# A change to a kernel

A Trainium2 kernel in raw Bass. Each change is traced through the code before it is run; then its result is given, and at the end why.

## The inputs

The reference program's inputs, by name, type and shape:

~~~text
x: float32 [50000, 64]
src: int32 [25000]
dst: int32 [25000]
edge_attr_16: float32 [25000, 16]
edge_attr_3: float32 [25000, 3]
edge_type_8: int32 [25000]
node_type_2: int32 [50000]
L0_gnn_W: float32 [4, 16, 64]
L0_gnn_W_edge: float32 [4, 16, 16]
L0_gnn_a: float32 [4, 48]
L0_gnn_ln_scale: float32 [64]
L0_gnn_ln_bias: float32 [64]
L1_gnn_We1: float32 [129, 64]
L1_gnn_be1: float32 [64]
L1_gnn_We2: float32 [64, 64]
L1_gnn_be2: float32 [64]
L1_gnn_Wa: float32 [64, 1]
L1_gnn_ba: float32 [1]
L1_gnn_Wn1: float32 [128, 64]
L1_gnn_bn1: float32 [64]
L1_gnn_Wn2: float32 [64, 64]
L1_gnn_bn2: float32 [64]
L2_gnn_W_self: float32 [64, 64]
L2_gnn_W_groups: float32 [2, 64, 64]
L3_gnn_W_self: float32 [64, 64]
L3_gnn_b_self: float32 [64]
L3_gnn_W: float32 [8, 64, 64]
L3_gnn_att_src: float32 [8, 64]
L3_gnn_att_dst: float32 [8, 64]
L3_gnn_bias: float32 [8, 64]
~~~

## The kernel

This version passes the check below. Parts that the changes do not touch are left out, as marked.

~~~python
from contextlib import ExitStack
import concourse.bass as bass
from concourse import mybir
F32 = mybir.dt.float32
BF16 = mybir.dt.bfloat16
I32 = mybir.dt.int32
ALU = mybir.AluOpType
ACT = mybir.ActivationFunctionType
AX = mybir.AxisListType
N = 50000
E = 25000
D = 64
P = 125
EJ = E // P
NK = N // P
G = 4
CH = EJ // G
RING = 4
NG = 8
NCH = NK // NG
R = 8
H = 4
HF = 16
LO = 256
HB = 98
# ... lines 26 to 32 left out
        self.sem, self.n = sem, 0
# ... lines 34 to 39 left out
    def __init__(self, sem, per, base=0, g=None):
        self.sem, self.per, self.base, self.n, self.g = sem, per, base, 0, g
# ... lines 42 to 55 left out
    def sem(self, name):
        if name not in self.sems:
            self.sems[name] = self.ctx.enter_context(self.nc.semaphore(name))
        self.raised.append(self.sems[name])
        return self.sems[name]
    def once(self, name):
        return self.ctx.enter_context(self.nc.semaphore(name))
    def passed(self, eng):
        eng.sem_inc(self.sems["waits_passed"], 1)
# ... lines 65 to 67 left out
            def _(sp):
                for s in self.raised:
                    sp.sem_clear(s)
                sp.sem_clear(self.sems["waits_passed"])
        self.raised = []
    def sb(self, name, shape, dt=F32, ctx=None):
        t = (ctx or self.ctx).enter_context(self.nc.sbuf_tensor(name, shape, dt))
        return t
# ... lines 76 to 82 left out
    g.n1p, g.wn1x, g.wn1g, g.wn2p, g.n3p, g.n4p = [g.sb(n, [128, 128]) for n in
                                                   ("n1p", "wn1x", "wn1g", "wn2p", "n3p", "n4p")]
    g.bn1p = g.sb("bn1p", [128, 1])
    g.onesb = g.sb("onesb", [3, P], BF16)
# ... lines 87 to 99 left out
    g.label = g.sb("label", [P, NK])
def load_and_constants(g):
# ... lines 102 to 105 left out
    with ExitStack() as ctx:
        sb = lambda n, s, d=F32: g.sb(n, s, d, ctx)
# ... lines 108 to 127 left out
        with nc.Block() as block:
            @block.sync
            def _(sp):
                def load(dst, src, short=False):
                    L[0] += 16
                    sp.dma_start(dst, src, allow_slow_non_contiguous=short).then_inc(ld, 16)
# ... lines 134 to 175 left out
            def _(pool):
                pool_n.up(pool.memset(g.ones[:, :], 1.0))
                pool_n.up(pool.memset(g.ident[:, :], 0.0))
                pool_n.up(pool.memset(bd[:, :], 1.0))
                pool_n.up(pool.memset(shift[:, :], 0.0))
                pool_n.up(pool.iota(iot[:, :], pattern=[[1, LO]], base=0, channel_multiplier=0))
                pool_n.here(pool)
                pool_n.up(pool.affine_select(out=g.ident[:, :], in_=g.ident[:, :], compare_op=ALU.not_equal,
                                             fill=1.0, base=0, pattern=[[-1, 128]], channel_multiplier=1))
                pool_n.up(pool.affine_select(out=shift[:, :], in_=shift[:, :], compare_op=ALU.not_equal,
                                             fill=1.0, base=D, pattern=[[-1, 128]], channel_multiplier=1))
                pool_n.up(pool.affine_select(out=bd[:, :], in_=bd[:, :], compare_op=ALU.is_ge, fill=0.0, base=0,
                                             pattern=[[-HF, H]], channel_multiplier=1))
                pool_n.here(pool)
                pool_n.up(pool.affine_select(out=bd[:, :], in_=bd[:, :], compare_op=ALU.is_ge, fill=0.0,
                                             base=HF - 1, pattern=[[HF, H]], channel_multiplier=-1))
            steps = {}
            @block.vector
            def _(v):
# ... lines 195 to 296 left out
            def _(t):
                t.wait_ge(pc, PREP)
                t.wait_ge(ld, L[0])
                t.wait_ge(vc, steps["small"])
                t_n.up(t.transpose(ps[:, 0:D], wd[:, :, :].rearrange("p b i -> p (b i)"), g.ident[0:D, 0:D]))
                t_n.up(t.matmul(ps2[:, 0:2 * H], wd[:, :, :].rearrange("p b i -> p (b i)"),
                                abd[:, 0:2, :].rearrange("p k h -> p (k h)"), start=True, stop=True))
                t_n.up(t.matmul(ps3[0:P, 0:D], g.ones[0:D, 0:P], wea[:, :, :].rearrange("p h k -> p (h k)"),
                                start=True, stop=True))
                t.wait_ge(vc, steps["ps_free"])
                t_n.up(t.transpose(ps2[:, 0:D], wg2[:, :, :].rearrange("p g i -> p (g i)"), g.ident[0:D, 0:D]))
                t_n.up(t.transpose(ps[:, 0:D], ws2[:, :, :].rearrange("p b i -> p (b i)"), g.ident[0:D, 0:D]))
                t_n.up(t.matmul(ps3[:, 0:R], shift[:, :], u3[0:D, 0:R], start=True, stop=True))
def histogram(g):
    sem = g.sem
    onehot, used, filled, zeroed = sem("hist_onehot"), sem("hist_used"), sem("hist_filled"), sem("hist_zeros")
    vc, tc = sem("base_vector"), sem("base_tensor")
    with ExitStack() as ctx:
# ... lines 315 to 318 left out
        total = g.sb("row_total", [HB, 2, 2], F32, ctx)
        prev = g.sb("row_prev", [HB, 2, 2], F32, ctx)
        before = g.sb("before", [HB, HB], F32, ctx)
        cnt = [g.ps(f"count{s}", [HB, 512], F32, ctx) for s in range(2)]
        rows = g.ps("rows", [HB, 4], F32, ctx)
        with g.nc.Block() as block:
            @block.vector
            def _(v):
# ... lines 327 to 361 left out
            def _(pool):
                n = Count(g.sem("before_mask"))
                n.up(pool.memset(before[:, :], 1.0))
                n.here(pool)
                n.up(pool.affine_select(out=before[:, :], in_=before[:, :], compare_op=ALU.is_gt, fill=0.0,
                                        base=0, pattern=[[1, HB]], channel_multiplier=-1))
                g.before_sem = n.sem
                n.up(pool.memset(g.strict[:, :], 1.0))
                n.here(pool)
                n.up(pool.affine_select(out=g.strict[:, :], in_=g.strict[:, :], compare_op=ALU.is_gt, fill=0.0,
                                        base=0, pattern=[[1, P]], channel_multiplier=-1))
            @block.tensor
            def _(t):
                t.wait_ge(zeroed, 1)
                for s in range(2):
                    t.matmul(cnt[s][:, :], zero[:, 0:HB], zero[:, :], start=True, stop=False,
                             skip_group_check=True)
# ... lines 379 to 386 left out
                for s in range(2):
                    last = t.matmul(cnt[s][:, :], zero[:, 0:HB], zero[:, :], start=False, stop=True,
                                    skip_group_check=True)
# ... lines 390 to 396 left out
def rank_and_scatter(g):
    sem = g.sem
    two = lambda n: [sem(f"{n}{s}") for s in range(2)]
    onehot, placed, summed, looked = sem("rank_onehot"), sem("rank_placed"), sem("rank_summed"), sem("rank_looked")
    turned, turned_out, same, masked = sem("rank_turned"), sem("rank_turned_out"), sem("rank_same"), sem("rank_masked")
    table_up, table_out = two("table_up"), two("table_out")
    staged, sent = sem("rank_staged"), [g.once(f"rank_sent{b}") for b in range(2)]
    zeroed, cleared = sem("zero_rows_made"), sem("aggregates_cleared")
    RC = 4
    with ExitStack() as ctx:
# ... lines 407 to 422 left out
        with g.nc.Block() as block:
            @block.vector
            def _(v):
# ... lines 426 to 455 left out
            def _(t):
                for s in range(2):
                    t.matmul(tab_ps[s][:, :], g.ident[0:HB, 0:HB], g.base[:, s, :], start=True, stop=False,
                             skip_group_check=True).then_inc(table_up[s], 1)
                t.sem_inc(looked, 1)
                def turn(q, b):
                    for s in range(2):
                        for h in range(2):
                            last = t.transpose(t_ps[b][:, s, h, 0:P], hi[q][:, s, h * HB:(h + 1) * HB], g.identb[0:P, 0:P])
                    last.then_inc(turned, 1)
# ... lines 466 to 498 left out
            def _(a):
                def copy_turned(b):
                    part = t_ps[b][:, :, :, 0:P]
                    a.activation(hitb[b][:, :, :, :], part, ACT.Copy).then_inc(turned_out, 1)
                    a.activation(hit[b][:, :, :, :], part, ACT.Copy).then_inc(turned_out, 1)
                def copy_table(s, b):
                    a.activation(tab[s][b][:, :], tab_ps[s][:, :], ACT.Copy).then_inc(table_out[s], 1)
# ... lines 506 to 508 left out
                a.wait_ge(turned, 1)
                copy_turned(0)
                with a.Fori(0, EJ // RING) as i:
                    for q in range(RING):
                        j, b = i * RING + q, q % 2
                        a.wait_ge(looked, j + 1)
                        a.wait_ge(turned, j + 2)
# ... lines 516 to 520 left out
            def _(pool):
                n = LoopCount(staged, 6, g=g)
                with pool.Fori(0, EJ // (2 * RC)) as i:
                    for b in range(2):
# ... lines 525 to 527 left out
                        pool.wait_ge(sent[b], i * (32 * RC))
# ... lines 529 to 533 left out
                        for s in range(2):
                            for k in range(RC):
                                pool.indirect_dma_start(
# ... lines 537 to 539 left out
                                    bounds_check=E - 1, oob_is_err=False).then_inc(sent[b], 16)
                for b in range(2):
                    pool.wait_ge(sent[b], EJ * 16)
            @block.sync
            def _(sp):
                sp.wait_ge(zeroed, 1)
                for aggr in g.aggr:
                    sp.dma_start(aggr.rearrange("(p a k) d -> p a (k d)", p=P, k=512 // D),
                                 zero[:, :].unsqueeze(1).broadcast_to([P, NK * D // 512, 512])).then_inc(cleared, 16)
                sp.wait_ge(cleared, 16 * len(g.aggr))
def read_orders(g):
    ld, pc, vc = g.sem("orders_loaded"), g.sem("orders_pool"), g.sem("orders_vector")
    with ExitStack() as ctx:
# ... lines 553 to 557 left out
        with g.nc.Block() as block:
            @block.gpsimd
            def _(pool):
                for s in range(2):
                    pool.memset(nxt[s][:, :], -1.0).then_inc(pc, 1)
                    pool.memset(prv[s][:, :], -1.0).then_inc(pc, 1)
            @block.sync
            def _(sp):
                sp.wait_ge(pc, 4)
                for s, f in ((0, DST), (1, SRC)):
                    flat = g.sorted[s].rearrange("(p j) r -> p j r", p=P)
                    sp.dma_start(rec[s][:, :, :], flat).then_inc(ld, 16)
                    sp.dma_start(prv[s][1:P, :], flat[0:P - 1, EJ - 1, f:f + 1],
                                 allow_slow_non_contiguous=True).then_inc(ld, 16)
                    sp.dma_start(nxt[s][0:P - 1, :], flat[1:P, 0, f:f + 1],
                                 allow_slow_non_contiguous=True).then_inc(ld, 16)
            @block.vector
            def _(v):
                n = Count(vc)
                v.wait_ge(ld, 96)
                for s, f in ((0, DST), (1, SRC)):
# ... lines 579 to 587 left out
                    n.up(v.scalar_tensor_tensor(rowf[:, :], same[:, :], SKIP, key, ALU.mult, ALU.add))
                    if s == 0:
                        n.up(v.tensor_copy(g.goes_on[:, :], same[:, :]))
                    n.here(v)
                    n.up(v.tensor_copy(g.out_row[s][:, :], rowf[:, :]))
                    n.up(v.tensor_tensor_scan(g.open[s][:, :], g.cont[s][:, :], g.ones[0:P, 0:1].broadcast_to([P, EJ]),
                                              1.0, ALU.mult, ALU.mult))
                    n.here(v)
                n.up(v.tensor_copy(g.etype[:, :], rec[0][:, :, TYPE]))
                n.up(v.tensor_copy(g.radial[:, :], rec[1][:, :, RADIAL]))
                n.up(v.tensor_copy(g.attn[:, :, :], rec[0][:, :, ATT:ATT + H].rearrange("p j h -> p h j")))
                n.here(v)
def gather(pool, g, rows, table, i, b, c, idx, dst, free, ready, n, sides, width=D):
    pool.wait_ge(free, c + 1)
    g.passed(pool)
    for k in range(sides):
        n.up(pool.tensor_copy(idx[:, k, :], rows[:, k, bass.ds(c * G, G)]))
    n.here(pool, i)
    for t in range(G):
        for k in range(sides):
# ... lines 608 to 621 stand in the diff
    turned, turned_out, made, made_free = sem("turned"), sem("turned_out"), sem("made"), sem("made_free")
    hidden, hidden_out = [sem(f"hidden{k}") for k in range(3)], [sem(f"hidden_out{k}") for k in range(3)]
    diag_ready, msg_ready = sem("diag"), sem("msg")
    with ExitStack() as ctx:
        sb = lambda n, s, d=F32: g.sb(f"{n}_e1", s, d, ctx)
        ps = lambda n, s, d=F32: g.ps(f"{n}_e1", s, d, ctx)
        idx = [sb(f"idx{b}", [P, 2, G], I32) for b in range(2)]
        rows = [sb(f"rows{b}", [P, G, 2 * D]) for b in range(2)]
        xt = [sb(f"xt{b}", [128, G * P]) for b in range(2)]
        first, gate, msg = sb("first", [D, G * P]), sb("gate", [D, G * P]), sb("msg", [D, G * P])
        second = [sb(f"second{b}", [D, G * P]) for b in range(2)]
        diag = [sb(f"diag{b}", [P, G, P]) for b in range(2)]
        tp = [ps(f"tp{b}", [128, G * P]) for b in range(2)]
        h_ps = [ps(f"h{k}", [D, G * P]) for k in range(3)]
        out = [ps(f"out{b}", [P, G, D]) for b in range(2)]
        with g.nc.Block() as block:
            @block.gpsimd
            def _(pool):
                n = LoopCount(copied, 4, g=g)
                with pool.Fori(0, CH // 2) as i:
                    for b in range(2):
                        gather(pool, g, g.ends_of[1], g.feat[1], i, b, i * 2 + b, idx[b], rows[b], turned, row_ready, n, 2)
            @block.tensor
            def _(t):
                t.sem_inc(turned, 2)
                def turn(c, b, has):
                    o = 1 - b
                    if has(0):
                        t.wait_ge(row_ready[b], (c - b) * (16 * G) + 32 * G)
                        for k in range(G):
                            last = t.transpose(tp[b][:, k * P:(k + 1) * P], rows[b][:, k, :], g.ident[0:P, 0:P])
                        last.then_inc(turned, 1)
                    if has(-3):
                        t.wait_ge(msg_ready, c - 2)
                        g.passed(t)
                        if has(-5):
                            t.wait_ge(made_free, c - 4)
                            g.passed(t)
                        for k in range(G):
                            last = t.transpose(out[o][:, k, :], msg[:, k * P:(k + 1) * P], g.ident[0:D, 0:D])
                        last.then_inc(made, 1)
                    if has(-1):
                        t.wait_ge(hidden_out[0], c)
                        g.passed(t)
                        t.matmul(h_ps[1][:, :], g.w2[:, :], first[:, :], start=True, stop=True).then_inc(hidden[1], 1)
                    if has(-2):
                        t.wait_ge(hidden_out[1], c - 1)
                        g.passed(t)
                        t.matmul(h_ps[2][:, :], g.wa[:, :], second[b][:, :], start=True, stop=True).then_inc(hidden[2], 1)
                    if has(0):
                        t.wait_ge(turned_out, c + 1)
                        t.matmul(h_ps[0][:, :], g.w1a[:, :], xt[b][:, :], start=True, stop=False)
                        t.wait_ge(diag_ready, c + 1)
                        t.matmul(h_ps[0][:, :], g.w1r[:, :], diag[b][:, :, :].rearrange("p k e -> p (k e)"),
                                 start=False, stop=True).then_inc(hidden[0], 1)
                turns(t, CH, 6, turn, 0, CH + 2)
            @block.scalar
            def _(a):
                def turn(c, b, has):
                    o = 1 - b
                    if has(0):
                        a.wait_ge(turned, c + 3)
                        if has(-2):
                            a.wait_ge(hidden[0], c - 1)
                        a.activation(xt[b][:, :], tp[b][:, :], ACT.Copy).then_inc(turned_out, 1)
                    if has(-1):
                        a.wait_ge(hidden[1], c)
                        if has(-3):
                            a.wait_ge(msg_ready, c - 2)
                        a.activation(second[o][:, :], h_ps[1][:, :], ACT.Silu, bias=g.be2[:, 0:1]).then_inc(hidden_out[1], 1)
                    if has(-2):
                        a.wait_ge(hidden[2], c - 1)
                        a.activation(gate[:, :], h_ps[2][:, :], ACT.Sigmoid, bias=g.ba[:, 0:1]).then_inc(hidden_out[2], 1)
                    if has(0):
                        a.wait_ge(hidden[0], c + 1)
                        a.activation(first[:, :], h_ps[0][:, :], ACT.Silu, bias=g.be1[:, 0:1]).then_inc(hidden_out[0], 1)
                turns(a, CH, 6, turn, 0, CH + 1)
            @block.vector
            def _(v):
                def turn(c, b, has):
                    o = 1 - b
                    if has(1):
                        if has(-1):
                            v.wait_ge(hidden[0], c)
                        v.tensor_tensor(diag[o][:, :, :], g.ident[0:P, 0:P].unsqueeze(1).broadcast_to([P, G, P]),
                                        g.radial[:, bass.ds((c + 1) * G, G)].unsqueeze(2).broadcast_to([P, G, P]), ALU.mult
                                        ).then_inc(diag_ready, 1)
                    if has(-3):
                        v.wait_ge(made, c - 2)
                        v.tensor_copy(g.val[:, bass.ds((c - 3) * G, G), :], out[o][:, :, :]).then_inc(made_free, 1)
                    if has(-2):
                        v.wait_ge(hidden_out[2], c - 1)
                        v.tensor_tensor(msg[:, :], second[b][:, :], gate[:, :], ALU.mult).then_inc(msg_ready, 1)
                turns(v, CH, 6, turn, -1, CH + 2)
def edges(g, layer):
    if layer == 1:
        return message_edges(g)
    sem = lambda n: g.sem(f"{n}_e")
    row_free, row_ready, copied = sem("rows_free"), [g.once(f"rows_ready{b}_e{layer}") for b in range(2)], sem("idx_copied")
    turned, turned_out, turned_free = sem("turned"), sem("turned_out"), sem("turned_free")
    made, made_free = sem("made"), sem("made_free")
    sides = 1 if layer == 2 else 2
    with ExitStack() as ctx:
        sb = lambda n, s, d=F32: g.sb(f"{n}_e{layer}", s, d, ctx)
        ps = lambda n, s, d=F32: g.ps(f"{n}_e{layer}", s, d, ctx)
        idx = [sb(f"idx{b}", [P, 2, G], I32) for b in range(2)]
        rows = [sb(f"rows{b}", [P, G, 2 * D]) for b in range(2)]
        xt = [sb(f"xt{b}", [128, G * P]) for b in range(2)]
        tp = [ps(f"tp{b}", [128, G * P]) for b in range(2)]
# ... lines 731 to 746 left out
        with g.nc.Block() as block:
            @block.gpsimd
            def _(pool):
                n = LoopCount(copied, 2 * sides, g=g)
                with pool.Fori(0, CH // 2) as i:
                    for b in range(2):
                        gather(pool, g, g.ends_of[0], table, i, b, i * 2 + b, idx[b], rows[b] if layer != 2 else lrow[b],
                               row_free, row_ready, n, sides, D if layer != 2 else g.LW)
            @block.tensor
            def _(t):
# ... lines 757 to 802 left out
            def _(a):
                with a.Fori(0, CH // 2) as i:
                    for b in range(2):
                        c = i * 2 + b
                        a.wait_ge(turned, c + 1)
                        a.wait_ge(turned_free, c + 1)
                        a.activation(xt[b][:, :], tp[b][:, :], ACT.Copy).then_inc(turned_out, 1)
            @block.vector
            def _(v):
# ... lines 812 to 819 left out
                with v.Fori(0, CH // 2) as i:
                    for b in range(2):
                        c = i * 2 + b
                        at = bass.ds(c * G, G)
# ... lines 824 to 865 left out
def carry_on(eng, n, turned, g, k, A, B, C, out, a_sb, row, a_ps, b_ps, c_ps, op0, op1, init, back=False):
# ... lines 867 to 889 left out
def segments(g, layer):
# ... lines 891 to 894 left out
    with ExitStack() as ctx:
        sb = lambda n, s, d=F32: g.sb(f"{n}_m{layer}", s, d, ctx)
# ... lines 897 to 899 left out
        if layer == 0:
# ... lines 901 to 904 left out
            drop, lowered, first = sb("drop", [P, EJ]), sb("lowered", [P, EJ]), sb("first", [P, EJ])
# ... lines 906 to 915 left out
        if layer in (1, 2):
            sizes = [(D, False)]
        with g.nc.Block() as block:
            @block.vector
            def _(v):
# ... lines 921 to 933 left out
                if layer == 0:
# ... lines 935 to 970 left out
                    for h in range(H):
                        part = g.val[:, :, h * HF:(h + 1) * HF]
# ... lines 973 to 1027 left out
                flat = g.val[:, :, :].rearrange("p j f -> p f j")
# ... lines 1029 to 1046 left out
            def _(a):
                if layer == 0:
                    a.wait_ge(vec, g.exp_in)
                    for x in (fac, w, wself):
                        last = a.activation(x[:, :, :], x[:, :, :], ACT.Exp)
                    last.then_inc(sca, 1)
                if layer == 3:
                    a.wait_ge(vec, g.exp_in)
                    for x in (w, es):
                        last = a.activation(x[:, :], x[:, :], ACT.Exp)
                    last.then_inc(sca, 1)
            @block.tensor
            def _(t):
                turn_carries(t, g, vec, ten, sizes, A, B, row, a_ps, b_ps, c_ps)
def scatter(g, layer):
    order = 1 if layer == 1 else 0
    step, staged, sent = g.sem("step_s"), g.sem("staged_s"), [g.once(f"sent{b}_s{layer}") for b in range(2)]
    copied = g.sem("idx_s")
    opn = g.open[order]
    with ExitStack() as ctx:
        stage = [g.sb(f"stage{b}_s{layer}", [P, G, D], F32, ctx) for b in range(2)]
        idx = [g.sb(f"idx{b}_s{layer}", [P, G], I32, ctx) for b in range(2)]
        with g.nc.Block() as block:
            @block.vector
            def _(v):
                n = LoopCount(step, 2 * (3 if layer == 0 else 2))
                with v.Fori(0, CH // 2) as i:
                    for b in range(2):
                        c = i * 2 + b
                        at = bass.ds(c * G, G)
                        v.wait_ge(sent[b], i * (16 * G))
                        if layer == 0:
                            for h in range(H):
                                f = slice(h * HF, (h + 1) * HF)
                                last = v.tensor_tensor(stage[b][:, :, f],
                                                       g.carry[:, f].unsqueeze(1).broadcast_to([P, G, HF]),
                                                       g.reach[:, h, at].unsqueeze(2).broadcast_to([P, G, HF]), ALU.mult)
                            n.up(last)
                        else:
                            n.up(v.tensor_tensor(stage[b][:, :, :], g.carry[:, :].unsqueeze(1).broadcast_to([P, G, D]),
                                                 opn[:, at].unsqueeze(2).broadcast_to([P, G, D]), ALU.mult))
                        n.here(v, i)
                        n.up(v.tensor_tensor(stage[b][:, :, :], stage[b][:, :, :], g.val[:, at, :], ALU.add))
                        n.here(v, i)
                        if layer == 0:
                            for h in range(H):
                                f = slice(h * HF, (h + 1) * HF)
                                last = v.tensor_tensor(stage[b][:, :, f], stage[b][:, :, f],
                                                       g.rz[:, h, at].unsqueeze(2).broadcast_to([P, G, HF]), ALU.mult)
                            n.up(last)
                            n.here(v, i)
                        v.sem_inc(staged, 1)
            @block.gpsimd
            def _(pool):
                n = LoopCount(copied, 2, g=g)
                with pool.Fori(0, CH // 2) as i:
                    for b in range(2):
                        c = i * 2 + b
                        pool.wait_ge(sent[b], i * (16 * G))
                        g.passed(pool)
                        n.up(pool.tensor_copy(idx[b][:, :], g.out_row[order][:, bass.ds(c * G, G)]))
                        n.here(pool, i)
                        pool.wait_ge(staged, c + 1)
                        g.passed(pool)
                        for k in range(G):
                            pool.indirect_dma_start(out=g.aggr[layer],
                                                    out_offset=bass.IndirectOffsetOnAxis(ap=idx[b][:, k:k + 1], axis=0),
                                                    in_=stage[b][:, k, :], in_offset=None,
                                                    bounds_check=N - 1, oob_is_err=False).then_inc(sent[b], 16)
                for b in range(2):
                    pool.wait_ge(sent[b], EJ * 8)
def nodes(g, layer):
# ... lines 1119 to 1125 stand in the diff
    PAIRS = NG // 2
    with ExitStack() as ctx:
# ... lines 1128 to 1136 stand in the diff
        if layer == 1:
            at = two("at", [128, PAIRS * P])
            tpa = [ps(f"tpa{b}", [128, PAIRS * P]) for b in range(2)]
            h_ps = [ps(f"h{b}", [128, PAIRS * P]) for b in range(2)]
            h_sb = two("h_sb", [128, PAIRS * P])
            lab = two("lab", [P, NG, g.LW])
            hidden, hidden_out = sem("hidden"), sem("hidden_out")
            padded = sem("lab_padded")
            lab_done, lab_sent = sem("lab_done"), [sem(f"lab_sent{b}") for b in range(2)]
        dense = {1: g.wn2p, 2: g.n3p, 3: g.n4p}[layer]
        bias = {1: g.bn2c, 3: g.b4c}.get(layer)
# ... lines 1148 to 1284 stand in the diff
    made, relu_done, exp_done, rooted1, rooted2 = sem("made"), sem("summed"), sem("squared"), sem("rooted"), sem("rooted2")
    squared1, squared2, centred1, centred2 = sem("squared1"), sem("squared2"), sem("centred1"), sem("centred2")
    shifted, sent, zeroed = sem("shifted"), [sem(f"sent{b}") for b in range(2)], sem("zeroed")
    elu_steps, norm1_steps, norm2_steps = sem("elu_steps"), sem("norm1_steps"), sem("norm2_steps")
    ELU, SUM1, MEAN1, PER_ELU = 1, 2, 3, 3
    Q1, INV1, SCALE1, ADDED, SUM2, MEAN2, PER_NORM1 = 1, 2, 3, 4, 5, 6, 6
    Q2, INV2, Y, PER_NORM2 = 1, 2, 3, 3
    PAIRS = NG // 2
    with ExitStack() as ctx:
        sb = lambda n, s, d=F32: g.sb(f"{n}_n0", s, d, ctx)
        ps = lambda n, s, d=F32: g.ps(f"{n}_n0", s, d, ctx)
        two = lambda n, s: [sb(f"{n}{b}", s) for b in range(2)]
        rows, arow, y, e, u, cd, sq1, sq2, xb, w, ce = [two(n, [P, NG, D]) for n in (
            "rows", "arow", "y", "e", "u", "cd", "sq1", "sq2", "xb", "w", "ce")]
        xt = two("xt", [128, PAIRS * P])
        mean1, mean2, q1, q2, sd1, sd2, rs1, rs2 = [two(n, [P, NG]) for n in (
            "mean1", "mean2", "q1", "q2", "sd1", "sd2", "rs1", "rs2")]
        eps = sb("eps", [P, 2])
        tp = [ps(f"tp{b}", [128, PAIRS * P]) for b in range(2)]
        out = [ps(f"out{b}", [P, NG, D]) for b in range(2)]
        src, asrc, dst = [table.rearrange("(p k) d -> p k d", p=P) for table in (g.feat[0], g.aggr[0], g.feat[1])]
        wide = lambda x: x[:, :].unsqueeze(2).broadcast_to([P, NG, D])
        flat = lambda x: x[:, :, :].rearrange("p k d -> p (k d)")
        with g.nc.Block() as block:
            @block.sync
            def _(sp):
                def turn(c, b, has):
                    if has(2):
                        if has(0):
                            sp.wait_ge(made, c + 1)
                            g.passed(sp)
                            sp.wait_ge(shifted, c + 1)
                            g.passed(sp)
                        at = bass.ds((c + 2) * NG, NG)
                        sp.dma_start(rows[b][:, :, :], src[:, at, :]).then_inc(row_in[b], 16)
                        sp.dma_start(arow[b][:, :, :], asrc[:, at, :]).then_inc(row_in[b], 16)
                    if has(-2):
                        sp.wait_ge(norm2_steps, (c - 2) * PER_NORM2 + Y)
                        g.passed(sp)
                        sp.dma_start(dst[:, bass.ds((c - 2) * NG, NG), :], y[b][:, :, :]).then_inc(sent[b], 16)
                turns(sp, NCH, 2, turn, -2, NCH + 1)
                for b in range(2):
                    sp.wait_ge(sent[b], NCH * 8)
            @block.tensor
            def _(t):
                def turn(c, b, has):
                    t.wait_ge(row_in[b], (c - b) * 16 + 32)
                    for k in range(PAIRS):
                        last = t.transpose(tp[b][:, k * P:(k + 1) * P],
                                           rows[b][:, 2 * k:2 * k + 2, :].rearrange("p k d -> p (k d)"), g.ident[0:P, 0:P])
                    last.then_inc(turned, 1)
                    if has(-2):
                        t.wait_ge(elu_steps, (c - 2) * PER_ELU + ELU)
                    t.matmul(flat(out[b]), g.ident[0:P, 0:P], flat(arow[b]), start=True, stop=False, skip_group_check=True)
                    t.wait_ge(turned_out, c + 1)
                    for k in range(PAIRS):
                        last = t.matmul(flat(out[b])[:, 2 * D * k:2 * D * (k + 1)], xt[b][:, k * P:(k + 1) * P], g.n1p[:, :],
                                        start=False, stop=True, skip_group_check=True)
                    last.then_inc(made, 1)
                turns(t, NCH, 2, turn, 0, NCH - 1)
            @block.scalar
            def _(a):
                a.activation(eps[:, 0:1], g.ones[0:P, 0:1], ACT.Copy, scale=1e-6).then_inc(zeroed, 1)
                a.activation(eps[:, 1:2], g.ones[0:P, 0:1], ACT.Copy, scale=1e-5).then_inc(zeroed, 1)
                a.wait_ge(zeroed, 2)
                def turn(c, b, has):
                    o = 1 - b
                    if has(-1):
                        a.wait_ge(centred1, c)
                        a.activation(sq1[o][:, :, :], cd[o][:, :, :], ACT.Square).then_inc(squared1, 1)
                    if has(-2):
                        a.wait_ge(centred2, c - 1)
                        a.activation(sq2[b][:, :, :], ce[b][:, :, :], ACT.Square).then_inc(squared2, 1)
                    if has(-1):
                        a.wait_ge(norm1_steps, (c - 1) * PER_NORM1 + Q1)
                        a.activation(sd1[o][:, :], q1[o][:, :], ACT.Sqrt, scale=1.0 / D, bias=eps[:, 0:1]).then_inc(rooted1, 1)
                    if has(-2):
                        a.wait_ge(norm2_steps, (c - 2) * PER_NORM2 + Q2)
                        a.activation(sd2[b][:, :], q2[b][:, :], ACT.Sqrt, scale=1.0 / D, bias=eps[:, 1:2]).then_inc(rooted2, 1)
                    if has(1):
                        a.wait_ge(made, c + 2)
                        a.activation(e[o][:, :, :], out[o][:, :, :], ACT.Relu, scale=-1.0).then_inc(relu_done, 1)
                        a.wait_ge(relu_done, c + 2)
                        a.activation(e[o][:, :, :], e[o][:, :, :], ACT.Exp, scale=-1.0).then_inc(exp_done, 1)
                    if has(2):
                        a.wait_ge(turned, c + 3)
                        a.activation(xt[b][:, :], tp[b][:, :], ACT.Copy).then_inc(turned_out, 1)
                turns(a, NCH, 2, turn, -2, NCH + 1)
            @block.vector
            def _(v):
                def turn(c, b, has):
                    o = 1 - b
                    if has(-1):
                        v.wait_ge(squared1, c)
                        v.tensor_reduce(q1[o][:, :], sq1[o][:, :, :], AX.X, ALU.add).then_inc(norm1_steps, 1)
                    if has(0):
# ... lines 1381 to 1384 left out
                        v.tensor_reduce(mean1[b][:, :], u[b][:, :, :], AX.X, ALU.add).then_inc(elu_steps, 1)
                        v.wait_ge(elu_steps, c * PER_ELU + SUM1)
                        v.tensor_scalar(mean1[b][:, :], mean1[b][:, :], -1.0 / D, None, ALU.mult).then_inc(elu_steps, 1)
                    if has(-2):
                        v.wait_ge(squared2, c - 1)
                        v.tensor_reduce(q2[b][:, :], sq2[b][:, :, :], AX.X, ALU.add).then_inc(norm2_steps, 1)
# ... lines 1391 to 1415 left out
            def _(pool):
                def turn(c, b, has):
                    o = 1 - b
                    if has(0):
                        pool.wait_ge(elu_steps, c * PER_ELU + MEAN1)
                        g.passed(pool)
                        pool.tensor_tensor(cd[b][:, :, :], u[b][:, :, :], wide(mean1[b]), ALU.add).then_inc(centred1, 1)
                    if has(-1):
                        pool.wait_ge(norm1_steps, (c - 1) * PER_NORM1 + MEAN2)
                        g.passed(pool)
                        pool.tensor_tensor(ce[o][:, :, :], w[o][:, :, :], wide(mean2[o]), ALU.add).then_inc(centred2, 1)
                    if has(1):
                        pool.wait_ge(row_in[o], (c + 1 - o) * 16 + 32)
                        g.passed(pool)
                        pool.tensor_tensor(xb[o][:, :, :], rows[o][:, :, :], g.lnw[:, 1, :].unsqueeze(1).broadcast_to([P, NG, D]),
                                           ALU.add).then_inc(shifted, 1)
                turns(pool, NCH, 2, turn, -1, NCH)
def build(nc, args, out, features, aggregates, labelled, sorted_, layers=4):
    with ExitStack() as ctx:
        g = Graph(nc, args, ctx)
        g.feat, g.aggr, g.out, g.labelled, g.sorted = [args["x"]] + features, aggregates, out, labelled, sorted_
# ... lines 1437 to 1459 left out
        for layer in range(layers):
# ... lines 1461 to 1463 left out
def kernel(**inputs):
# ... lines 1465 to 1477 left out
    labelled = nc.dram_tensor("labelled", (N, 72), F32, kind="Internal").ap()
# ... lines 1479 to 1482 left out
~~~

## The check

Each version is built for the chip and then run in the instruction-level simulator with its race detector on. The run must end, and the outputs must be finite and agree with the reference within bounds. A version can fail by a data race, a semaphore race, a deadlock, NaN or inf, wrong values, a read of memory that it has not written, or a refusal by the build. The simulator fills memory that was never written with NaN and refuses most reads of bytes that still belong to an earlier tile. The race detector takes semaphore waits and drains, with what follows from them, as order. Queue order serves between TensorE's matmuls and transposes, except in the row-tile case below; on another engine it does not order a compute instruction's write after an earlier compute instruction's read, whatever the distance. It also counts as data races, when nothing orders them, two engines on one PSUM bank and 32-partition quadrant, reads included; two matmuls from different row tiles of one tiling mode into one bank and quadrant; and two Pool instructions in which different Q7 cores both read or both write the same 16 partitions, the cores being counted from each operand's start partition. A wait on an engine's compute instruction covers its earlier compute instructions. Most reads of SBUF or PSUM bytes last written under another tensor's name are refused, padding included.

## Change 1, to the kernel above

~~~diff
--- before.py
+++ after.py
@@ -608,14 +608,15 @@
             pool.indirect_dma_start(out=dst[:, t, k * width:(k + 1) * width], out_offset=None, in_=table,
                                     in_offset=bass.IndirectOffsetOnAxis(ap=idx[:, k, t:t + 1], axis=0),
                                     bounds_check=N - 1, oob_is_err=False).then_inc(ready[b], 16)
-def turns(eng, total, ahead, turn, first, last):
+def turns(eng, total, ahead, turn, first, last, ring=2):
     for c in range(first, ahead):
-        turn(c, c % 2, lambda k, c=c: 0 <= c + k < total)
-    with eng.Fori(0, (total - 2 * ahead) // 2) as i:
-        for b in range(2):
-            turn(i * 2 + (b + ahead), b, lambda k: True)
+        turn(c, c % ring, lambda k, c=c: 0 <= c + k < total)
+    assert (total - 2 * ahead) % ring == 0
+    with eng.Fori(0, (total - 2 * ahead) // ring) as i:
+        for b in range(ring):
+            turn(i * ring + (b + ahead), (b + ahead) % ring, lambda k: True)
     for c in range(total - ahead, last + 1):
-        turn(c, c % 2, lambda k, c=c: 0 <= c + k < total)
+        turn(c, c % ring, lambda k, c=c: 0 <= c + k < total)
 def message_edges(g):
     sem = lambda n: g.sem(f"{n}_e")
     row_ready, copied = [g.once(f"rows_ready{b}_e1") for b in range(2)], sem("idx_copied")
@@ -1119,7 +1120,8 @@
     if layer == 0:
         return first_nodes(g)
     sem = lambda n: g.sem(f"{n}_n")
-    row_in, row_free, turned, turned_out = [sem(f"in{b}") for b in range(2)], sem("free"), sem("turned"), sem("turned_out")
+    lag = 2 if layer == 1 else 1
+    row_in, turned, turned_out = [sem(f"in{q}") for q in range(4)], sem("turned"), sem("turned_out")
     made, summed, squared, reduced, rooted = sem("made"), sem("summed"), sem("squared"), sem("reduced"), sem("rooted")
     inverse, y_done, sent = sem("inverse"), sem("y_done"), [sem(f"sent{b}") for b in range(2)]
     zeroed = sem("zeroed")
@@ -1128,9 +1130,10 @@
         sb = lambda n, s, d=F32: g.sb(f"{n}_n{layer}", s, d, ctx)
         ps = lambda n, s, d=F32: g.ps(f"{n}_n{layer}", s, d, ctx)
         two = lambda n, s: [sb(f"{n}{b}", s) for b in range(2)]
-        rows, arow, y, v_sb = [two(n, [P, NG, D]) for n in ("rows", "arow", "y", "v")]
+        rows, arow = [[sb(f"{n}{q}", [P, NG, D]) for q in range(4)] for n in ("rows", "arow")]
+        y, v_sb = [two(n, [P, NG, D]) for n in ("y", "v")]
         xt = two("xt", [128, PAIRS * P])
-        sq, q, sd, rs = two("sq", [P, NG, D]), two("q", [P, NG]), two("sd", [P, NG]), two("rs", [P, NG])
+        sq, q_sb, sd, rs = two("sq", [P, NG, D]), two("q", [P, NG]), two("sd", [P, NG]), two("rs", [P, NG])
         eps = sb("eps", [P, 1])
         out = [ps(f"out{b}", [P, NG, D]) for b in range(2)]
         tp = [ps(f"tp{b}", [128, PAIRS * P]) for b in range(2)]
@@ -1148,137 +1151,126 @@
         by_part = lambda table: table.rearrange("(p k) d -> p k d", p=P)
         src, asrc, labelled = by_part(g.feat[layer]), by_part(g.aggr[layer]), by_part(g.labelled)
         dst = by_part(g.feat[layer + 1] if layer < 3 else g.out)
+        all_turns = lambda eng, turn, first, last: turns(eng, NCH, 5, turn, first, last, ring=4)
         with g.nc.Block() as block:
             @block.sync
             def _(sp):
-                def load(c, b):
-                    sp.dma_start(rows[b][:, :, :], src[:, bass.ds(c * NG, NG), :]).then_inc(row_in[b], 16)
-                    sp.dma_start(arow[b][:, :, :], asrc[:, bass.ds(c * NG, NG), :]).then_inc(row_in[b], 16)
-                def store(c, b):
-                    sp.dma_start(dst[:, bass.ds(c * NG, NG), :], y[b][:, :, :]).then_inc(sent[b], 16)
-                    if layer == 1:
-                        sp.wait_ge(lab_done, c * 2 + 6)
+                def turn(c, q, has):
+                    if has(2):
+                        at, into = bass.ds((c + 2) * NG, NG), (q + 2) % 4
+                        if has(-2):
+                            sp.wait_ge(summed, c - 1)
+                            g.passed(sp)
+                        sp.dma_start(rows[into][:, :, :], src[:, at, :]).then_inc(row_in[into], 16)
+                        sp.dma_start(arow[into][:, :, :], asrc[:, at, :]).then_inc(row_in[into], 16)
+                    if has(-lag - 2):
+                        j, b = c - (lag + 2), (q - lag) % 2
+                        at = bass.ds(j * NG, NG)
+                        sp.wait_ge(y_done, j + 1)
                         g.passed(sp)
-                        sp.dma_start(labelled[:, bass.ds(c * NG, NG), :], lab[b][:, :, :]).then_inc(lab_sent[b], 16)
-                for b in range(2):
-                    load(b, b)
-                with sp.Fori(0, NCH // 2 - 1) as i:
-                    for b in range(2):
-                        sp.wait_ge(row_free, i * 2 + b + 1)
-                        g.passed(sp)
-                        load(i * 2 + (2 + b), b)
-                    for b in range(2):
-                        sp.wait_ge(y_done, i * 2 + b + 1)
-                        g.passed(sp)
-                        store(i * 2 + b, b)
-                for b in range(2):
-                    sp.wait_ge(y_done, NCH - 1 + b)
-                    store(NCH - 2 + b, b)
+                        sp.dma_start(dst[:, at, :], y[b][:, :, :]).then_inc(sent[b], 16)
+                        if layer == 1:
+                            sp.wait_ge(lab_done, j * 2 + 2)
+                            g.passed(sp)
+                            sp.dma_start(labelled[:, at, :], lab[b][:, :, :]).then_inc(lab_sent[b], 16)
+                all_turns(sp, turn, -2, NCH + lag + 1)
                 for b in range(2):
                     sp.wait_ge(sent[b], NCH * 8)
                     if layer == 1:
                         sp.wait_ge(lab_sent[b], NCH * 8)
             @block.tensor
             def _(t):
-                with t.Fori(0, NCH // 2) as i:
-                    for b in range(2):
-                        c = i * 2 + b
-                        t.wait_ge(row_in[b], i * 32 + 32)
+                def turn(c, q, has):
+                    b, o = q % 2, (q + 1) % 2
+                    if has(0):
+                        t.wait_ge(row_in[q], (c - q) * 8 + 32)
                         for side, to in ((rows, tp), (arow, tpa)) if layer == 1 else ((rows, tp),):
                             for k in range(PAIRS):
                                 last = t.transpose(to[b][:, k * P:(k + 1) * P],
-                                                   side[b][:, 2 * k:2 * k + 2, :].rearrange("p k d -> p (k d)"),
+                                                   side[q][:, 2 * k:2 * k + 2, :].rearrange("p k d -> p (k d)"),
                                                    g.ident[0:P, 0:P])
                             last.then_inc(turned, 1)
-                    if layer == 1:
-                        for b in range(2):
-                            c = i * 2 + b
-                            t.wait_ge(turned_out, c * 2 + 2)
-                            t.matmul(h_ps[b][:, :], g.wn1x[:, :], xt[b][:, :], start=True, stop=False)
-                            t.matmul(h_ps[b][:, :], g.wn1g[:, :], at[b][:, :], start=False, stop=True).then_inc(hidden, 1)
-                    for b in range(2):
-                        c = i * 2 + b
-                        if layer == 1:
-                            t.wait_ge(hidden_out, c + 1)
-                        else:
-                            t.wait_ge(turned_out, c + 1)
-                        t.wait_ge(summed, c + 1)
-                        flat = out[b][:, :, :].rearrange("p k d -> p (k d)")
+                    if layer == 1 and has(-1):
+                        t.wait_ge(turned_out, c * 2)
+                        t.matmul(h_ps[o][:, :], g.wn1x[:, :], xt[o][:, :], start=True, stop=False)
+                        t.matmul(h_ps[o][:, :], g.wn1g[:, :], at[o][:, :], start=False, stop=True).then_inc(hidden, 1)
+                    if has(-lag):
+                        kb = (q - lag) % 2
+                        t.wait_ge(hidden_out if layer == 1 else turned_out, c - (lag - 1))
+                        if has(-lag - 2):
+                            t.wait_ge(summed, c - (lag + 1))
+                        flat = out[kb][:, :, :].rearrange("p k d -> p (k d)")
                         if bias is not None:
-                            t.matmul(flat, g.onesb[:, :], bias[:, :, :].rearrange("p k d -> p (k d)"), start=True, stop=False, skip_group_check=True)
-                        lhs = h_sb[b] if layer == 1 else xt[b]
+                            t.matmul(flat, g.onesb[:, :], bias[:, :, :].rearrange("p k d -> p (k d)"), start=True,
+                                     stop=False, skip_group_check=True)
+                        lhs = h_sb[kb] if layer == 1 else xt[kb]
                         for k in range(PAIRS):
                             last = t.matmul(flat[:, 2 * D * k:2 * D * (k + 1)], lhs[:, k * P:(k + 1) * P], dense[:, :],
                                             start=bias is None, stop=True, skip_group_check=True)
                         last.then_inc(made, 1)
+                all_turns(t, turn, 0, NCH - 1 + lag)
             @block.scalar
             def _(a):
                 a.activation(eps[:, :], g.ones[0:P, 0:1], ACT.Copy, scale=1e-5).then_inc(zeroed, 1)
                 a.wait_ge(zeroed, 1)
-                with a.Fori(0, NCH // 2) as i:
-                    for b in range(2):
-                        c = i * 2 + b
-                        a.wait_ge(made, c + 1)
-                        if layer == 1:
-                            a.wait_ge(turned, c * 2 + 1)
-                            a.activation(xt[b][:, :], tp[b][:, :], ACT.Copy).then_inc(turned_out, 1)
-                            a.wait_ge(turned, c * 2 + 2)
-                            a.activation(at[b][:, :], tpa[b][:, :], ACT.Copy).then_inc(turned_out, 1)
-                        else:
-                            a.wait_ge(turned, c + 1)
-                            a.activation(xt[b][:, :], tp[b][:, :], ACT.Copy).then_inc(turned_out, 1)
-                    if layer == 1:
-                        for b in range(2):
-                            a.wait_ge(hidden, i * 2 + b + 1)
-                            a.activation(h_sb[b][:, :], h_ps[b][:, :], ACT.Silu, bias=g.bn1p[:, 0:1]).then_inc(hidden_out, 1)
-                    for b in range(2):
-                        a.wait_ge(summed, i * 2 + b + 3)
-                        a.activation(sq[b][:, :, :], v_sb[b][:, :, :], ACT.Square).then_inc(squared, 1)
-                    for b in range(2):
-                        a.wait_ge(reduced, i * 2 + b + 1)
-                        a.activation(sd[b][:, :], q[b][:, :], ACT.Sqrt, scale=1.0 / D, bias=eps[:, 0:1]).then_inc(rooted, 1)
+                def turn(c, q, has):
+                    b, o, jb = q % 2, (q + 1) % 2, (q - lag - 1) % 2
+                    if has(0):
+                        if has(-2):
+                            a.wait_ge(hidden if layer == 1 else made, c - 1)
+                        for k, (to, part) in enumerate(((xt, tp), (at, tpa)) if layer == 1 else ((xt, tp),)):
+                            a.wait_ge(turned, c * lag + (k + 1))
+                            a.activation(to[b][:, :], part[b][:, :], ACT.Copy).then_inc(turned_out, 1)
+                    if has(-lag - 1):
+                        a.wait_ge(summed, c - lag)
+                        a.activation(sq[jb][:, :, :], v_sb[jb][:, :, :], ACT.Square).then_inc(squared, 1)
+                        a.wait_ge(reduced, c - lag)
+                        a.activation(sd[jb][:, :], q_sb[jb][:, :], ACT.Sqrt, scale=1.0 / D, bias=eps[:, 0:1]).then_inc(rooted, 1)
+                    if layer == 1 and has(-1):
+                        a.wait_ge(hidden, c)
+                        if has(-3):
+                            a.wait_ge(made, c - 2)
+                        a.activation(h_sb[o][:, :], h_ps[o][:, :], ACT.Silu, bias=g.bn1p[:, 0:1]).then_inc(hidden_out, 1)
+                all_turns(a, turn, 0, NCH + lag)
             @block.vector
             def _(v):
-                v.sem_inc(summed, 2)
-                if layer == 1:
-                    v.sem_inc(lab_done, 4)
-                v.sem_inc(made, 2)
-                with v.Fori(0, NCH // 2) as i:
-                    for b in range(2):
-                        c = i * 2 + b
-                        v.wait_ge(made, c + 3)
-                        v.tensor_tensor(v_sb[b][:, :, :], out[b][:, :, :], (rows if layer == 1 else arow)[b][:, :, :],
+                def turn(c, q, has):
+                    kq, kb, jb = (q - lag) % 4, (q - lag) % 2, (q - lag - 1) % 2
+                    if has(-lag - 1):
+                        v.wait_ge(squared, c - lag)
+                        v.tensor_reduce(q_sb[jb][:, :], sq[jb][:, :, :], AX.X, ALU.add).then_inc(reduced, 1)
+                    if has(-lag):
+                        v.wait_ge(made, c - (lag - 1))
+                        v.tensor_tensor(v_sb[kb][:, :, :], out[kb][:, :, :], (rows if layer == 1 else arow)[kq][:, :, :],
                                         ALU.add).then_inc(summed, 1)
-                        v.wait_ge(summed, c + 3)
-                        v.sem_inc(row_free, 1)
-                    for b in range(2):
-                        v.wait_ge(squared, i * 2 + b + 1)
-                        v.tensor_reduce(q[b][:, :], sq[b][:, :, :], AX.X, ALU.add).then_inc(reduced, 1)
-                    for b in range(2):
-                        c = i * 2 + b
-                        v.wait_ge(rooted, c + 1)
-                        v.reciprocal(rs[b][:, :], sd[b][:, :]).then_inc(inverse, 1)
-                        v.wait_ge(inverse, c + 1)
-                        v.wait_ge(sent[b], i * 16)
-                        if layer == 1:
-                            v.wait_ge(lab_done, i * 4 + (2 * b + 1))
-                        scale = rs[b][:, :].unsqueeze(2).broadcast_to([P, NG, D])
-                        v.tensor_tensor(y[b][:, :, :], v_sb[b][:, :, :], scale, ALU.mult).then_inc(y_done, 1)
-            @block.gpsimd
-            def _(pool):
-                if layer == 1:
+                    if has(-lag - 1):
+                        v.wait_ge(rooted, c - lag)
+                        v.reciprocal(rs[jb][:, :], sd[jb][:, :]).then_inc(inverse, 1)
+                        v.wait_ge(inverse, c - lag)
+                        if has(-lag - 3):
+                            v.wait_ge(sent[jb], (c - (lag + 1 + jb)) * 8)
+                            if layer == 1:
+                                v.wait_ge(lab_done, (c - (lag + 2)) * 2 - 1)
+                        v.tensor_tensor(y[jb][:, :, :], v_sb[jb][:, :, :],
+                                        rs[jb][:, :].unsqueeze(2).broadcast_to([P, NG, D]), ALU.mult).then_inc(y_done, 1)
+                all_turns(v, turn, 0, NCH + lag)
+            if layer == 1:
+                @block.gpsimd
+                def _(pool):
                     for b in range(2):
                         pool.memset(lab[b][:, :, D:], 0.0).then_inc(padded, 1)
                     pool.wait_ge(padded, 2)
-                    with pool.Fori(0, NCH // 2) as i:
-                        for b in range(2):
-                            c = i * 2 + b
-                            pool.wait_ge(lab_sent[b], i * 16)
-                            pool.wait_ge(y_done, c + 1)
+                    def turn(j, q, has):
+                        b = q % 2
+                        if has(-2):
+                            pool.wait_ge(lab_sent[b], (j - b) * 8)
                             g.passed(pool)
-                            pool.tensor_copy(lab[b][:, :, 0:D], y[b][:, :, :]).then_inc(lab_done, 1)
-                            pool.tensor_copy(lab[b][:, :, D:D + 1], g.label[:, bass.ds(c * NG, NG)].unsqueeze(2)
-                                             ).then_inc(lab_done, 1)
+                        pool.wait_ge(y_done, j + 1)
+                        g.passed(pool)
+                        pool.tensor_copy(lab[b][:, :, 0:D], y[b][:, :, :]).then_inc(lab_done, 1)
+                        pool.tensor_copy(lab[b][:, :, D:D + 1], g.label[:, bass.ds(j * NG, NG)].unsqueeze(2)
+                                         ).then_inc(lab_done, 1)
+                    all_turns(pool, turn, 0, NCH - 1)
 def first_nodes(g):
     sem = lambda n: g.sem(f"{n}_n")
     row_in, turned, turned_out = [sem(f"in{b}") for b in range(2)], sem("turned"), sem("turned_out")
~~~

### Trace

1. The diff, hunk by hunk.
- `turns` gains `ring`, an assert, and the slot `(b + ahead) % ring`. All callers are touched.
- `nodes`: `lag` is 2 for layer 1, else 1. `row_in` grows to four semaphores and `row_free` goes.
- `rows` and `arow` become rings of four. `q` is renamed `q_sb`.
- All engines move to `all_turns` (ahead 5, ring 4). The head starts on `summed`, `lab_done` and `made` go, and so does `v.wait_ge(summed, c + 3)`. Touched: `tp`, `tpa`, `h_ps`, `out`, `xt`, `at`, `h_sb`, `v_sb`, `sq`, `q_sb`, `sd`, `rs`, `y`, `lab`.

2. `turns`. NK = 400, NCH = 50, CH = 50. The asserts hold: 40 % 4, 38 % 2 and 46 % 2 are all 0. With an even `ahead` and ring 2 the slot stays `b`, so the old callers are unchanged. The new loop covers c = 5..44 with q = c % 4. The offsets asked run from -5 to +2, so chunks 0..46 are all real and `has` may answer True.

3. Space. Four more tiles of 8 × 64 × 4 = 2048 bytes add 8 KiB per partition. The total cannot be formed, since other allocations are left out. PSUM tiles are unchanged.

4. Loads. `t.wait_ge(row_in[q], (c - q) * 8 + 32)` gives 32 at c = 0, 64 at c = 4, and 416 at c = 49 (q = 1, 13 fills of 32). Can chunk c+2 overwrite chunk c-2 early? `sp.wait_ge(summed, c - 1)` is the sum of chunk c-2. That sum waited on `made`, which follows the transposes and TensorE's wait on `row_in`. Both readers and the semaphore's reuse are ordered by that one line.

5. `tp[b]` and `tpa[b]`. The transposes of chunk c must follow the copy of chunk c-2. In layer 1, turn c-1 waited `turned_out ≥ 2(c-1)`; for c = 2 that is 2, both copies of chunk 0. With lag 1, turn c-1 waited `turned_out ≥ c-1`. The ScalarE wait `turned ≥ c * lag + (k + 1)` matches two increments per chunk in layer 1 and one otherwise.

6. `xt`, `at`, `h_ps`, `h_sb`, `out`.
- The copy into `xt[b]` waits `hidden` or `made` ≥ c-1, the reader of chunk c-2.
- `h_ps[o]` for chunk c-1: turn c-1 waited `hidden_out ≥ c-2`, the Silu of chunk c-3.
- `h_sb[o]` waits `made ≥ c-2`, chunk c-3.
- `out[kb]` waits `summed ≥ c-lag-1`, the read two chunks back, which also keeps the two engines off one bank.

7. `sq`, `q_sb`, `sd`, `rs`, for chunk j = c-lag-1.
- Square(j) follows ScalarE's wait on `reduced` for j-1, which covers reduce(j-2).
- Reduce(j) follows VectorE's wait on `rooted` for j-1, so Sqrt(j-2) has read `q_sb`.
- Sqrt(j) waits `reduced ≥ j+1`, covering reciprocal(j-2).
- Reciprocal(j) waits `rooted ≥ j+1`, which follows reduce(j) and so the multiply of j-2.
Each tile is written under its own name before its first read.

8. `y` and `lab`. `sent[jb] ≥ (j - jb) * 8` is 16 at j = 2 and 384 at j = 49. The `lab_done` wait is `(c - 4) * 2 - 1` = 2j-3; at j = 2 that is 1, the Pool copy of `y[0]` for chunk 0. The store waits 2j+2, both copies. Pool waits `lab_sent[b] ≥ (j - b) * 8` before it rewrites `lab[b]`. The final 400 equals 25 stores of 16 per slot.

9. `v_sb[kb]`. The sum of chunk k = c-lag writes it. Chunk k-2 has two readers in that slot. The Square is closed by `v.wait_ge(squared, c - lag)`. The other is `v.tensor_tensor(y[jb], v_sb[jb], ...)`, the last VectorE instruction of turn c-1. Layer 1 by hand:
- turn 3: reduce(0), sum(1), reciprocal(0), wait `inverse ≥ 1`, multiply(0) reads `v_sb[0]`.
- turn 4: wait `squared ≥ 2`, reduce(1), wait `made ≥ 3`, sum(2) writes `v_sb[0]`.
Queue order on VectorE does not count for a write after a read. Does either wait follow from multiply(0) or a later VectorE instruction?

10. `squared ≥ 2` is Square(1) at ScalarE turn 4. ScalarE has by then waited `summed ≥ 2` (sum(1)), `reduced ≥ 1` (reduce(0)), `hidden ≥ 3`, `turned ≥ 10`. Sum(1) and reduce(0) both precede multiply(0). `turned ≥ 10` needs `row_in[0] ≥ 64`, issued at sync turn 2 after `summed ≥ 1`. The first `y_done` wait on the sync queue comes at turn 4, after the load of chunk 6. This path reaches no later than sum(1).

11. `made ≥ 3` is TensorE turn 4. Its waits are `row_in[0] ≥ 64`, `turned_out ≥ 8`, `hidden_out ≥ 3` (ScalarE turn 3, behind `reduced ≥ 1`) and `summed ≥ 1`. Reduce(1) does come after multiply(0), but the one wait on it is ScalarE's at turn 4. That feeds `hidden_out = 4` and `rooted = 2`, which VectorE meets only after sum(2). The write of `v_sb[0]` is therefore unordered against the read.

12. What covered this pair in the old code? For slot 0, `v.wait_ge(inverse, c + 1)` of the odd chunk fell between multiply and the next sum. For slot 1, the removed `v.wait_ge(summed, c + 3)` of the next even chunk did. The new order puts no wait on VectorE's own work between them. A middle trip shows the same gap: turn 22 writes `v_sb[0]` for chunk 20, multiply(18) read it at turn 21, and the newest `y_done` behind `made` is that of chunk 15. It recurs up to k = 49. With lag 1, made(k) waits on the copy at ScalarE turn k, behind reduce(k-3), so layers 2 and 3 share the fault.

13. Deadlock? TensorE turn c needs the load of sync turn c-2, which needs sum(c-4) and the store of chunk c-lag-5. ScalarE turn c waits on sum(c-lag-1) from VectorE turn c-1, then on reduce at the head of VectorE turn c, which needs only that Square. `made` for VectorE turn c needs ScalarE turn c-1. Outside Pool, every wait points to an earlier turn or an earlier place in the same turn; Pool's turn j waits for VectorE's turn j+3 and the sync queue's turn j+2, which wait for nothing later on Pool than its turn j-2. The tails run to NCH+lag and NCH+lag+1, reaching chunk 49 on each engine.

14. Forecast. The build should accept the kernel, the counts agree, and no cycle appears. One fault stands on every schedule: the VectorE write of `v_sb[kb]` after the VectorE read of the same bytes by the multiply into `y`, with no semaphore chain between them. It should be met first in layer 1 at turn 4, sum(2) against multiply(0), and be reported as a data race.

Verdict before the run: it fails with a data race (chance of passing: 6 in 100).

### Result

The version failed with a data race.

~~~text
RaceCondition: Single-core race (core 0)
WRITE(v0_n1) without proper synchronization with prior op READ(v0_n1) which is DVE instruction #4898, but this WRITE is only synchronized with DVE instructions through #4897.
Prior Instruction I-4476 : DVE TensorTensor wait:S[inverse_n]>=1 out=[dt.float32@y0_n1_set:[[512, 125], [1, 512]]] in=[dt.float32@v0_n1_set:[[512, 125], [1, 512]], dt.float32@rs0_n1_set:[[8, 125], [1, 8], [0, 64]]] op=AluOpType.mult  update:S[y_done_n]++1
Current Instruction I-4480 : DVE TensorTensor wait:S[made_n]>=3 out=[dt.float32@v0_n1_set:[[512, 125], [1, 512]]] in=[dt.float32@out0_n1_set:[[512, 125], [1, 512]], dt.float32@rows2_n1_set:[[512, 125], [1, 512]]] op=AluOpType.add  update:S[summed_n]++1
~~~

## Trying a fix

Steps 9 to 12 found it: I-4476, DVE #4898, is multiply(0) reading `v0_n1`; I-4480 is sum(2), whose order reaches only #4897 despite `made_n` >= 3. The sum needs a wait on multiply(k-2)'s own `y_done`; one line serves every layer.

~~~diff
--- before.py
+++ after.py
@@ -1241,4 +1241,6 @@
                         v.tensor_reduce(q_sb[jb][:, :], sq[jb][:, :, :], AX.X, ALU.add).then_inc(reduced, 1)
                     if has(-lag):
+                        if has(-lag - 2):
+                            v.wait_ge(y_done, c - (lag + 1))
                         v.wait_ge(made, c - (lag - 1))
                         v.tensor_tensor(v_sb[kb][:, :, :], out[kb][:, :, :], (rows if layer == 1 else arow)[kq][:, :, :],
~~~

Sum(k), with k = c-lag, now waits for `y_done` >= k-1, the increment of multiply(k-2): 1 at layer 1's turn 4 and 48 for chunk 49. That multiply stands earlier in the same queue, so no cycle arises. Later increments follow the counted ones, and no space is added. The other VectorE rewrites, `q_sb`, `rs` and `y`, already have chains. The remaining risk is a fault the first race hid, in the tails or layers 2 and 3. Chance of passing: 88 in 100.

The patched version passed the check.

The run confirms that the added wait cures the fault; the patched version was not run on a chip. The wait orders this pair, and the re-pipelining stays. "Every layer" in the cause is too wide: the line serves layers 1 to 3, since layer 0 runs `first_nodes`. "Needs" is too strict: any wait that reaches multiply(k-2) orders the pair, such as one on reduce(k-1) placed before the sum.

## Why change 1 failed

The check states the rule: outside TensorE, queue order does not order a compute instruction's write after an earlier compute instruction's read. Before the change, the waits on `inverse` for slot 0 and on `summed` for slot 1 supplied that order.

Harm on a chip is not settled. The Trainium skill, "VectorE: DVE Perf Modes", measures stale same-engine reads after writes, removed by one intervening op; here a reduce stands between a read and a later write.

The trace in hindsight. Steps 9 to 11 decided it, with the reported pair and `made ≥ 3`.

Step 12 is false in "the newest `y_done` behind `made` is that of chunk 15". That is the newest explicit wait. `made ≥ 21` needs `hidden_out ≥ 21`, ScalarE turn 21, behind `reduced ≥ 19`; reduce(18) covers multiply(17). The right value is 17, and multiply(18) stays unordered.

Step 3 rested on left-out allocations; the build accepted them. The patched version keeps every wait of steps 4 to 8 and 13 and adds one, so its pass agrees with them, though it does not test the orders of steps 4 to 8 without that wait. Step 13 is inexact about the tails: TensorE's ends at `NCH - 1 + lag` and Pool's at `NCH - 1`, and both still reach chunk 49. The same race in layers 2 and 3 was not shown by a run of its own; the added wait covers them.

To carry over. When a loop on any engine but TensorE is re-pipelined over reused tiles, list for each slot the same engine's last read and next write, and find the semaphore chain or drain that orders the write after that read. A removed or moved wait on the engine's own counter may have been that chain.
